# Final MoE combine: prefetching expert output pairs into idle buffers over two DMA queues, and moving the output store

A Trainium2 kernel in raw Bass, reviewed for correctness before it was run.

## The reference

~~~python
import numpy as np
import jax
import jax.numpy as jnp
def _softmax(x, axis=-1):
    return jax.nn.softmax(x, axis=axis)
def _gelu(x):
    return jax.nn.gelu(x, approximate=True)
def _silu(x):
    return jax.nn.silu(x)
def _sigmoid(x):
    return jax.nn.sigmoid(x)
def _layernorm(x, axis=-1, eps=1e-05):
    m = jnp.mean(x, axis=axis, keepdims=True)
    v = jnp.var(x, axis=axis, keepdims=True)
    return (x - m) / jnp.sqrt(v + eps)
def _scatter_add(tgt, idx, src, axis=0):
    return tgt.at[idx].add(src)
def _segment_sum(src, seg, n):
    return jax.ops.segment_sum(src, seg, n)
kernel_name = 'mk_gnn_ffn_d2_gnn_r16_655976'
def setup_inputs(seed: int=0):
    np.random.seed(seed)
    _w = jnp.asarray
    def _rec_inputs():
        import jax
        import jax.numpy as jnp
        _gk = jax.random.key(seed)
        x = -0.0003713 + 1 * jax.random.normal(jax.random.fold_in(_gk, 1), (3125, 256), jnp.float32)
        _s = jax.random.randint(jax.random.fold_in(_gk, 2), (25000,), 0, 3125, jnp.int32)
        _d = jax.random.randint(jax.random.fold_in(_gk, 3), (25000,), 0, 3125, jnp.int32)
        _loop = jnp.arange(3125, dtype=jnp.int32)
        src = jnp.concatenate([_s, _d, _loop])
        dst = jnp.concatenate([_d, _s, _loop])
        _o = jnp.argsort(dst, stable=True)
        src = src[_o]
        dst = dst[_o]
        edge_type_4 = jax.random.randint(jax.random.fold_in(_gk, 13), (53125,), 0, 4, jnp.int32)
        return (x, src, dst, edge_type_4)
    x, src, dst, edge_type_4 = _rec_inputs()
    def _L0_gnn_setup():
        import jax, jax.numpy as jnp
        import numpy as np
        N = 3125
        E = 50000
        IN_F = 256
        OUT_F = 64
        NHEAD = 4
        ALPHA = 0.2
        def _gat_forward(x, W, a_l, a_r, edge):
            n = x.shape[0]
            row, col = (edge[0], edge[1])
            h = (x @ W).reshape(n, NHEAD, OUT_F)
            hl = jnp.sum(a_l * h, axis=-1)
            hr = jnp.sum(a_r * h, axis=-1)
            e = jax.nn.leaky_relu(hl[row] + hr[col], negative_slope=ALPHA)
            e_max = jax.ops.segment_max(e, row, num_segments=n)
            e_max = jnp.where(jnp.isfinite(e_max), e_max, 0.0)
            ee = jnp.exp(e - e_max[row])
            denom = jax.ops.segment_sum(ee, row, num_segments=n)
            att = ee / denom[row]
            msg = att[:, :, None] * h[col]
            out_h = jax.ops.segment_sum(msg, row, num_segments=n)
            return out_h.reshape(n, NHEAD * OUT_F)
        key = jax.random.key(seed)
        k1, k2, k3, k4, k5 = jax.random.split(key, 5)
        x = jax.random.normal(k1, (N, IN_F), dtype=jnp.float32)
        edge = jax.random.randint(k2, (2, E), 0, N, dtype=jnp.int32)
        stdv_W = float(np.sqrt(6.0 / (IN_F + OUT_F * NHEAD)))
        W = jax.random.uniform(k3, (IN_F, OUT_F * NHEAD), jnp.float32, -stdv_W, stdv_W)
        stdv_a = float(np.sqrt(6.0 / (NHEAD + OUT_F)))
        a_l = jax.random.uniform(k4, (1, NHEAD, OUT_F), jnp.float32, -stdv_a, stdv_a)
        a_r = jax.random.uniform(k5, (1, NHEAD, OUT_F), jnp.float32, -stdv_a, stdv_a)
        return {'x': x, 'edge': edge, 'W': W, 'a_l': a_l, 'a_r': a_r}
    _L0_gnn_all = _L0_gnn_setup()
    _L0_gnn_in = {k: v for k, v in _L0_gnn_all.items() if k in ('W', 'a_l', 'a_r')}
    del _L0_gnn_all
    def _L0_ffn_setup():
        import jax, jax.numpy as jnp
        import numpy as np
        B, S, D = (8, 256, 256)
        H = 4 * D
        CAPACITY = 0.5
        key = jax.random.key(seed)
        ks = jax.random.split(key, 6)
        x = jax.random.normal(ks[0], (B, S, D), dtype=jnp.float32)
        attention_mask = jnp.zeros((B, 1, 1, S), dtype=jnp.float32)
        wr = jax.random.normal(ks[1], (D, 1), dtype=jnp.float32) * 0.02
        br = jnp.zeros((1,), dtype=jnp.float32)
        w1 = jax.random.normal(ks[2], (D, H), dtype=jnp.float32) * 0.02
        b1 = jnp.zeros((H,), dtype=jnp.float32)
        w2 = jax.random.normal(ks[3], (H, D), dtype=jnp.float32) * 0.02
        b2 = jnp.zeros((D,), dtype=jnp.float32)
        return {'x': x, 'attention_mask': attention_mask, 'wr': wr, 'br': br, 'w1': w1, 'b1': b1, 'w2': w2, 'b2': b2}
    _L0_ffn_all = _L0_ffn_setup()
    _L0_ffn_in = {k: v for k, v in _L0_ffn_all.items() if k in ('attention_mask', 'wr', 'br', 'w1', 'b1', 'w2', 'b2')}
    del _L0_ffn_all
    def _L1_gnn_setup():
        import jax, jax.numpy as jnp
        import numpy as np
        N_NODES = 3125
        N_EDGES = 25000
        D_IN = 256
        D_OUT = 256
        N_REL = 4
        key = jax.random.key(seed)
        ks = jax.random.split(key, 7)
        x = jax.random.normal(ks[0], (N_NODES, D_IN), dtype=jnp.float32)
        src = jax.random.randint(ks[1], (N_EDGES,), 0, N_NODES, dtype=jnp.int32)
        dst = jax.random.randint(ks[2], (N_EDGES,), 0, N_NODES, dtype=jnp.int32)
        edge_type = jax.random.randint(ks[3], (N_EDGES,), 0, N_REL, dtype=jnp.int32)
        scale_in = 1.0 / np.sqrt(D_IN)
        self_W = jax.random.uniform(ks[4], (D_IN, D_OUT), dtype=jnp.float32, minval=-scale_in, maxval=scale_in)
        self_b = jax.random.uniform(ks[5], (D_OUT,), dtype=jnp.float32, minval=-scale_in, maxval=scale_in)
        rel_W = jax.random.uniform(ks[6], (N_REL, D_IN, D_OUT), dtype=jnp.float32, minval=-scale_in, maxval=scale_in)
        return {'x': x, 'src': src, 'dst': dst, 'edge_type': edge_type, 'self_W': self_W, 'self_b': self_b, 'rel_W': rel_W}
    _L1_gnn_all = _L1_gnn_setup()
    _L1_gnn_in = {k: v for k, v in _L1_gnn_all.items() if k in ('self_W', 'self_b', 'rel_W')}
    del _L1_gnn_all
    def _L1_ffn_setup():
        import jax, jax.numpy as jnp
        import numpy as np
        NUM_EXPERTS = 8
        TOP_K = 2
        B, S, D = (8, 512, 256)
        def _moe(tokens, router_w, w1, b1, w2, b2):
            N = tokens.shape[0]
            E = router_w.shape[0]
            logits = tokens.astype(jnp.float32) @ router_w.astype(jnp.float32).T
            probs = jax.nn.softmax(logits, axis=-1)
            rw, re = jax.lax.top_k(probs, TOP_K)
            if TOP_K > 1:
                rw = rw / jnp.maximum(rw.sum(-1, keepdims=True), 1e-12)
            rw = rw.astype(tokens.dtype)
            combine = jnp.zeros((N, E), tokens.dtype).at[jnp.arange(N)[:, None], re].set(rw)
            out = tokens
            for e in range(E):
                h = jax.nn.gelu(tokens @ w1[e] + b1[e], approximate=False)
                y = h @ w2[e] + b2[e]
                out = out + combine[:, e:e + 1] * y
            return out
        key = jax.random.key(seed)
        ks = jax.random.split(key, 4)
        scale = 1.0 / np.sqrt(D).astype(np.float32)
        return {'input_embeddings': jax.random.normal(ks[0], (B, S, D), jnp.float32), 'router_w': jax.random.normal(ks[1], (NUM_EXPERTS, D), jnp.float32) * scale, 'w1': jax.random.normal(ks[2], (NUM_EXPERTS, D, D), jnp.float32) * scale, 'b1': jnp.zeros((NUM_EXPERTS, D), jnp.float32), 'w2': jax.random.normal(ks[3], (NUM_EXPERTS, D, D), jnp.float32) * scale, 'b2': jnp.zeros((NUM_EXPERTS, D), jnp.float32)}
    _L1_ffn_all = _L1_ffn_setup()
    _L1_ffn_in = {k: v for k, v in _L1_ffn_all.items() if k in ('router_w', 'w1', 'b1', 'w2', 'b2')}
    del _L1_ffn_all
    return {'x': x, 'src': src, 'dst': dst, 'edge_type_4': edge_type_4, 'L0_gnn_W': _L0_gnn_in['W'], 'L0_gnn_a_l': _L0_gnn_in['a_l'], 'L0_gnn_a_r': _L0_gnn_in['a_r'], 'L0_ffn_attention_mask': _L0_ffn_in['attention_mask'], 'L0_ffn_wr': _L0_ffn_in['wr'], 'L0_ffn_br': _L0_ffn_in['br'], 'L0_ffn_w1': _L0_ffn_in['w1'], 'L0_ffn_b1': _L0_ffn_in['b1'], 'L0_ffn_w2': _L0_ffn_in['w2'], 'L0_ffn_b2': _L0_ffn_in['b2'], 'L1_gnn_self_W': _L1_gnn_in['self_W'], 'L1_gnn_self_b': _L1_gnn_in['self_b'], 'L1_gnn_rel_W': _L1_gnn_in['rel_W'], 'L1_ffn_router_w': _L1_ffn_in['router_w'], 'L1_ffn_w1': _L1_ffn_in['w1'], 'L1_ffn_b1': _L1_ffn_in['b1'], 'L1_ffn_w2': _L1_ffn_in['w2'], 'L1_ffn_b2': _L1_ffn_in['b2']}
def reference(x, src, dst, edge_type_4, L0_gnn_W, L0_gnn_a_l, L0_gnn_a_r, L0_ffn_attention_mask, L0_ffn_wr, L0_ffn_br, L0_ffn_w1, L0_ffn_b1, L0_ffn_w2, L0_ffn_b2, L1_gnn_self_W, L1_gnn_self_b, L1_gnn_rel_W, L1_ffn_router_w, L1_ffn_w1, L1_ffn_b1, L1_ffn_w2, L1_ffn_b2):
    import jax
    import jax.numpy as jnp
    def _L0_gnn_ref(x, edge, W, a_l, a_r):
        import jax, jax.numpy as jnp
        import numpy as np
        N = 3125
        E = 50000
        IN_F = 256
        OUT_F = 64
        NHEAD = 4
        ALPHA = 0.2
        def _gat_forward(x, W, a_l, a_r, edge):
            n = x.shape[0]
            row, col = (edge[0], edge[1])
            h = (x @ W).reshape(n, NHEAD, OUT_F)
            hl = jnp.sum(a_l * h, axis=-1)
            hr = jnp.sum(a_r * h, axis=-1)
            e = jax.nn.leaky_relu(hl[row] + hr[col], negative_slope=ALPHA)
            e_max = jax.ops.segment_max(e, row, num_segments=n)
            e_max = jnp.where(jnp.isfinite(e_max), e_max, 0.0)
            ee = jnp.exp(e - e_max[row])
            denom = jax.ops.segment_sum(ee, row, num_segments=n)
            att = ee / denom[row]
            msg = att[:, :, None] * h[col]
            out_h = jax.ops.segment_sum(msg, row, num_segments=n)
            return out_h.reshape(n, NHEAD * OUT_F)
        return _gat_forward(x, W, a_l, a_r, edge)
    def _L0_ffn_ref(x, attention_mask, wr, br, w1, b1, w2, b2):
        import jax, jax.numpy as jnp
        import numpy as np
        B, S, D = (8, 256, 256)
        H = 4 * D
        CAPACITY = 0.5
        b, s, d = x.shape
        weights = (jnp.einsum('bsd,do->bso', x, wr) + br)[..., 0]
        k = max(1, int(CAPACITY * s))
        kk = k - 1 if k > 1 else 1
        _, idx = jax.lax.top_k(weights, k)
        sel_idx = idx[:, :kk]
        sel = jnp.take_along_axis(x, sel_idx[:, :, None], axis=1)
        h = jax.nn.gelu(jnp.einsum('bkd,dh->bkh', sel, w1) + b1)
        y = jnp.einsum('bkh,hd->bkd', h, w2) + b2
        w_sel = jnp.take_along_axis(weights, sel_idx, axis=1)
        y = y * w_sel[..., None]
        batch_idx = jnp.arange(b)[:, None]
        processed = jnp.zeros_like(x).at[batch_idx, sel_idx].set(y)
        return processed + x
    def _L1_gnn_ref(x, src, dst, edge_type, self_W, self_b, rel_W):
        import jax, jax.numpy as jnp
        import numpy as np
        N_NODES = 3125
        N_EDGES = 25000
        D_IN = 256
        D_OUT = 256
        N_REL = 4
        num_nodes = x.shape[0]
        x_src = x[src]
        msgs = jnp.zeros((src.shape[0], D_OUT), dtype=x.dtype)
        for r in range(N_REL):
            mask = (edge_type == r)[:, None]
            msgs = jnp.where(mask, x_src @ rel_W[r], msgs)
        agg = jax.ops.segment_sum(msgs, dst, num_segments=num_nodes)
        deg = jax.ops.segment_sum(jnp.ones_like(dst, dtype=x.dtype), dst, num_segments=num_nodes)
        deg = jnp.clip(deg, 1.0, None)[:, None]
        return jax.nn.relu(x @ self_W + self_b + agg / deg)
    def _L1_ffn_ref(input_embeddings, router_w, w1, b1, w2, b2):
        import jax, jax.numpy as jnp
        import numpy as np
        NUM_EXPERTS = 8
        TOP_K = 2
        B, S, D = (8, 512, 256)
        def _moe(tokens, router_w, w1, b1, w2, b2):
            N = tokens.shape[0]
            E = router_w.shape[0]
            logits = tokens.astype(jnp.float32) @ router_w.astype(jnp.float32).T
            probs = jax.nn.softmax(logits, axis=-1)
            rw, re = jax.lax.top_k(probs, TOP_K)
            if TOP_K > 1:
                rw = rw / jnp.maximum(rw.sum(-1, keepdims=True), 1e-12)
            rw = rw.astype(tokens.dtype)
            combine = jnp.zeros((N, E), tokens.dtype).at[jnp.arange(N)[:, None], re].set(rw)
            out = tokens
            for e in range(E):
                h = jax.nn.gelu(tokens @ w1[e] + b1[e], approximate=False)
                y = h @ w2[e] + b2[e]
                out = out + combine[:, e:e + 1] * y
            return out
        b, s, d = input_embeddings.shape
        tokens = input_embeddings.reshape(b * s, d)
        return _moe(tokens, router_w, w1, b1, w2, b2).reshape(b, s, d)
    edge_index = jnp.stack([src, dst])
    x = x + _L0_gnn_ref(_layernorm(x, axis=-1), edge_index, L0_gnn_W, L0_gnn_a_l, L0_gnn_a_r)
    x = x + _L0_ffn_ref(_layernorm(x, axis=-1)[None], L0_ffn_attention_mask, L0_ffn_wr, L0_ffn_br, L0_ffn_w1, L0_ffn_b1, L0_ffn_w2, L0_ffn_b2)[0]
    x = x + _L1_gnn_ref(_layernorm(x, axis=-1), src, dst, edge_type_4, L1_gnn_self_W, L1_gnn_self_b, L1_gnn_rel_W)
    x = x + _L1_ffn_ref(_layernorm(x, axis=-1)[None], L1_ffn_router_w, L1_ffn_w1, L1_ffn_b1, L1_ffn_w2, L1_ffn_b2)[0]
    return x
_drawn_inputs = setup_inputs
def setup_inputs(seed=0):
    import zlib
    import numpy as np
    out = dict(_drawn_inputs(seed))
    spreads = {'L0_ffn_b1': (0.0, 0.8),
     'L0_ffn_b2': (0.0, 0.541),
     'L1_ffn_b1': (0.0, 0.475),
     'L1_ffn_b2': (0.0, 0.336)}
    factors = {'L0_ffn_wr': 3.177, 'L0_ffn_w1': 3.824, 'L0_ffn_w2': 3.382, 'L1_gnn_self_b': 3.544}
    for name, (base, spread) in spreads.items():
        noise = np.random.default_rng([zlib.crc32(name.encode()), seed]).standard_normal(out[name].shape)
        drawn = base * np.exp(spread * noise) if base else spread * noise
        out[name] = jnp.asarray(drawn.astype(out[name].dtype))
    for name, factor in factors.items():
        out[name] = (out[name] * factor).astype(out[name].dtype)
    return out
~~~

## The kernel before

This version passed the check below.

Parts that the change does not touch are left out, as marked.

~~~python
from contextlib import ExitStack
import concourse.bass as bass
from concourse import mybir
ALU = mybir.AluOpType
ACT = mybir.ActivationFunctionType
AX = mybir.AxisListType.X
F32 = mybir.dt.float32
F16 = mybir.dt.float16
BF16 = mybir.dt.bfloat16
I32 = mybir.dt.int32
U16 = mybir.dt.uint16
ENG = mybir.EngineType
RMAX = bass.bass_isa.ReduceOp.max
N = 3125
E = 53125
D = 256
NP = 125
NT = N // NP
EC = E // NP
HEADS = 4
HD = D // HEADS
REL = 4
HID = 4 * D
HC = HID // 128
EXP = 8
TOPK = 1561
EPS = 1e-5
SLOPE = 0.2
PAIR = 256
PAIRS = (E + NT * (PAIR - 1)) // PAIR
COLS = 2 * PAIRS
GRP = 8
GROUPS = COLS // GRP
QUADS = GRP // 2
RING = 2 * GRP
TURNS = GROUPS // 2
SORT_N = 17
SORT_STEPS = EC // SORT_N
CHUNKS = ((0, 5), (5, 9), (9, 13), (13, 17))
BY_ACT, BY_DVE = 12, 14
AW = 260
U5 = 5
SETS = NT // U5
SPLIT = ((0, 375), (375, 250))
BIG = 12582912.0
LOW = 2048
MOE_TILES = (2 * N + EXP * 127) // 128
MOE_BODY = 14
MOE_HALF = MOE_BODY // 2
MOE_TURNS = MOE_TILES // MOE_BODY
W1B = 2 * D + D + 2
KTH = 32
assert GROUPS * GRP == COLS and TURNS * 2 == GROUPS and SORT_STEPS * SORT_N == EC
assert MOE_TURNS * MOE_BODY == MOE_TILES and 2 * SORT_STEPS < GROUPS
class Steps:
    def __init__(self):
        self.n = 0
    def up(self):
        self.n += 1
        return 1
class Floor:
    def __init__(self, nc, at):
        self.nc, self.at = nc, at
    def tile(self, name, shape, dt=F32):
# ... lines 65 to 69 left out
        assert self.at <= 229344, (name, self.at)
        return t
def build(nc, x, src, dst, etype, W, a_l, a_r, wr, br, w1, b1, w2, b2,
          self_W, self_b, rel_W, router, mw1, mb1, mw2, mb2, out):
    ctx = ExitStack()
    sem = lambda name: ctx.enter_context(nc.semaphore(name))
    sems = lambda name, n: [sem(f"{name}_{k}") for k in range(n)]
    ps = ctx.enter_context(nc.psum_tensor("ps", [128, 8, 512], F32))
    h_tab = nc.dram_tensor("h_tab", [N, AW], F32, kind="Internal").ap()
    y_tab = nc.dram_tensor("y_tab", [REL * N, D], F32, kind="Internal").ap()
    w_tab = nc.dram_tensor("w_tab", [N], F32, kind="Internal").ap()
    xn_tab = nc.dram_tensor("xn_tab", [N, D], F32, kind="Internal").ap()
    y_nodes = nc.dram_tensor("y_nodes", [2 * N + MOE_TILES * 128, D], F32, kind="Internal").ap()
    base = Floor(nc, 16512)
    ident, ones, before, upto, lower, iota_n = (base.tile(n, [128, 128]) for n in ("ident", "ones", "before", "upto", "lower", "iota_n"))
    iota_c, iota_r = base.tile("iota_c", [128, COLS], F16), base.tile("iota_r", [128, 128], F16)
    zeros_e = base.tile("zeros_e", [128, EC], F16)
    xa = base.tile("xa", [NP, NT, D])
    acc = base.tile("acc", [NP, NT * AW])
    acc3 = acc[:, :].rearrange("p (t c) -> p t c", c=AW)
    gath = base.tile("gath", [128, RING, AW])
    hot = base.tile("hot", [128, RING, NP])
    stats = base.tile("stats", [NP, NT, 6])
    first_root = base.tile("first_root", [1, 1])
    mean, var, tmp25, rstd, nmr = (base.tile(n, [NP, NT]) for n in ("mean", "var", "tmp25", "rstd", "nmr"))
    xs = base.tile("xs", [NP, U5, D])
    xt = base.tile("xt", [128, U5, 2, NP])
    local = {g: base.tile(f"local_{g}", [128, COLS]) for g in "ab"}
    index = {g: base.tile(f"index_{g}", [128, COLS], I32) for g in "ab"}
    acc_at = {g: base.tile(f"acc_at_{g}", [1, PAIRS], I32) for g in "ab"}
    hl_at = {g: base.tile(f"hl_at_{g}", [1, PAIRS], I32) for g in "ab"}
    hl_parts = base.tile("hl_parts", [NP, NT * 3 * HEADS], BF16)
    gmax = base.tile("gmax", [128, HEADS])
    keys = {g: base.tile(f"key_{g}", [NP, EC], I32) for g in "ab"}
    type_i = base.tile("type_i", [NP, EC], I32)
    low = Floor(nc, base.at)
    w_cat = low.tile("w_cat", [128, 2, 264])
    w_t = low.tile("w_t", [128, 2, D])
    a_bd = low.tile("a_bd", [128, 2, 8])
    hbuf = low.tile("hbuf", [NP, U5, AW])
    hrl = low.tile("hrl", [128, NT, 2 * HEADS])
    hl_r = low.tile("hl_r", [NP, NT, HEADS])
    gm = low.tile("gm", [128, HEADS])
    plan = {g: low.tile(f"plan_{g}", [NP, 4, EC]) for g in "ab"}
    cnt, offs = (low.tile(n, [NP, NT]) for n in ("cnt", "offs"))
    tot = low.tile("tot", [NT, 4])
    starts = low.tile("starts", [NT, NT])
    reach = low.tile("reach", [NT, PAIRS])
    pair_tile = low.tile("pair_tile", [1, PAIRS])
    key_f, tile_f, pos, tmp_e, oth_f = (low.tile(n, [NP, EC]) for n in ("key_f", "tile_f", "pos", "tmp_e", "oth_f"))
    in_tile = low.tile("in_tile", [NP, NT, EC], F16)
    hi_s = low.tile("hi_s", [128, COLS])
    hot_c = low.tile("hot_c", [NP, SORT_N, COLS], F16)
    hot_r = low.tile("hot_r", [NP, SORT_N, 128], F16)
    pay = low.tile("pay", [NP, 2, SORT_N, 128], F16)
    hot_t = low.tile("hot_t", [NP, 2, GRP, 128], BF16)
    hle = low.tile("hle", [128, 2, GRP * HEADS])
    score = low.tile("score", [128, 2, 2, GRP * HEADS])
    expo = low.tile("expo", [128, 2, GRP * HEADS])
    mid = Floor(nc, base.at)
    wide = mid.tile("wide", [128, NT * D])
    self_s = mid.tile("self_s", [128, 2, D])
    sb_s = mid.tile("sb_s", [NP, D])
    moe_at = mid.at
    rel_s = mid.tile("rel_s", [128, 2, REL, D])
    ybuf_at = mid.at
    hid = mid.tile("hid", [128, HC, U5 * NP])
    w1_s = mid.tile("w1_s", [128, 2, HID])
    w2_s = mid.tile("w2_s", [128, HC, D])
    b1_s = mid.tile("b1_s", [128, HC])
    b2_s, wr_s = mid.tile("b2_s", [NP, D]), mid.tile("wr_s", [NP, D])
    br_s = mid.tile("br_s", [NP, 1])
    w_turned = mid.tile("w_turned", [NT, NP])
    w_dot, w_col, gate = (mid.tile(n, [NP, NT]) for n in ("w_dot", "w_col", "gate"))
    w_all = mid.tile("w_all", [NP, N])
    junk_d = mid.tile("junk_d", [NP, D])
    above = mid.tile("above", [NP, NT, 3])
    junk = mid.tile("junk", [NP, N], BF16)
    same = mid.tile("same", [NP, NP])
    dinv = mid.tile("dinv", [NP, NT, HEADS])
    xn_t = wide[:, 0:2 * N].rearrange("p (k n) -> p k n", k=2)
    xb = wide[0:NP, :].rearrange("p (t d) -> p t d", d=D)
    ybuf = Floor(nc, ybuf_at).tile("ybuf", [NP, U5, REL, D])
    end = Floor(nc, moe_at)
    w1b = end.tile("w1b", [128, EXP, W1B])
    mw2_s = end.tile("mw2_s", [128, EXP * 2 * D])
    r_s = end.tile("r_s", [EXP, D])
    r_t = end.tile("r_t", [128, 2, EXP])
    logit, prob, comb, sel, place, top, order = (
        end.tile(n, [NP, NT, EXP]) for n in ("logit", "prob", "comb", "sel", "place", "top", "order"))
    s1, s2 = (end.tile(n, [NP, NT]) for n in ("s1", "s2"))
    tile_id, row_id = end.tile("tile_id", [NP, 2, NT]), end.tile("row_id", [NP, 1])
    node_f, kth, empty, dump, dest_f = (end.tile(n, [128, MOE_TILES]) for n in ("node_f", "kth", "empty", "dump", "dest_f"))
    dest_i, node_i = (end.tile(n, [128, MOE_TILES], I32) for n in ("dest_i", "node_i"))
    cnt_e, offs_e = (end.tile(n, [NP, EXP]) for n in ("cnt_e", "offs_e"))
    tot_e = end.tile("tot_e", [EXP, 3])
    starts_e = end.tile("starts_e", [EXP, EXP])
    reach_e = end.tile("reach_e", [EXP, MOE_TILES])
    tile_e = end.tile("tile_e", [1, MOE_TILES])
    at_w1, at_w2 = (end.tile(n, [1, MOE_TILES], I32) for n in ("at_w1", "at_w2"))
    slot, slot_row, slot_col, coef = (end.tile(n, [NP, 2, NT]) for n in ("slot", "slot_row", "slot_col", "coef"))
    w1_now = end.tile("w1_now", [128, 2, 2, D])
    y_buf = end.tile("y_buf", [128, MOE_BODY, D])
    free = hot[:, :, :].rearrange("p s n -> p (s n)")
    x_t, hid_e = (free[:, j * 512:(j + 1) * 512].rearrange("p (b k n) -> p b k n", b=2, k=2) for j in range(2))
    hot_er = acc[:, 0:NT * 128].bitcast(F16).rearrange("p (j r) -> p j r", r=128)
    hot_ec = wide[0:NP, 0:2 * NT * MOE_TILES].bitcast(F16).rearrange("p (k t v c) -> p k t v c", k=2, v=2, c=MOE_TILES)
    w1_flat = w1b[:, :, :].rearrange("p e n -> p (e n)")
    vector_step, scalar_step, pool_step = sem("vector_step"), sem("scalar_step"), sem("pool_step")
# ... lines 179 to 210 left out
    routed, route_made = sem("routed"), sem("route_made")
    er_col, er_tile, er_row, er_hot, nodes_made = (sem(n) for n in ("er_col", "er_tile", "er_row", "er_hot", "nodes_made"))
    moe_ready = sem("moe_ready")
    turned, first_done, second_done, gelu_e, rows_in, staged, y_done = (
        sem(n) for n in ("turned", "first_done", "second_done", "gelu_e", "rows_in", "staged", "y_done"))
    y_put = sems("y_put", MOE_BODY)
    y_in, combined, out_stored = sems("y_in", U5), sem("combined"), sem("out_stored")
    ring = lambda k: (k % 2) * GRP
    matrix = lambda m: m.rearrange("(k p) n -> p k n", p=128)
    flat = lambda tile, t: tile[:, t, :]
    acc_cols = lambda t, n: acc[:, t * AW:t * AW + n]
    rows3 = lambda tile: tile.rearrange("p (s h) -> p s h", h=HEADS)
    b8 = lambda tile: tile[:, :].unsqueeze(2).to_broadcast([NP, NT, EXP])
    spread = lambda v, n: v.unsqueeze(len(v.shape)).to_broadcast([*v.shape, n])
    TURN = {"h": 0, "ffn": NT, "rel": 2 * NT, "self": 3 * NT, "moe": 4 * NT}
    def offsets(engine, table, at, n, top_value):
        return nc.values_load_multi_w_load_instructions(
            table[0:1, at:at + n], engines=[engine], min_val=0, max_val=top_value,
            skip_runtime_bounds_check_because="the tile or expert is the minimum of a count and the last one")[1]
    def setup_pool(p):
# ... lines 231 to 239 left out
        p.memset(hrl[:, :, :], -3.0e38).then_inc(pool_ready, 1)
        p.memset(acc[:, :], 0.0).then_inc(pool_ready, 1)
    def setup_sync(s):
        ev = lambda v: v.rearrange("(p c) -> p c", c=EC)
# ... lines 244 to 248 left out
        for h in range(HEADS):
            for k, a in ((0, a_r), (4, a_l)):
                s.dma_start(a_bd[(h % 2) * HD:(h % 2 + 1) * HD, h // 2, k + h:k + h + 1],
                            a[0, h, :].rearrange("(d o) -> d o", o=1)).then_inc(a_in, 16)
        s.dma_start(xa[:, :, :], x.rearrange("(t p) d -> p t d", p=NP)).then_inc(x_in, 16)
    def count_tiles(v, g):
        v.tensor_copy(key_f[:, :], keys[g][:, :]).then_inc(vector_step, vn.up())
# ... lines 256 to 331 left out
    def h_scalar(a):
# ... lines 333 to 338 left out
        for step in range(NT + 2):
            t = step
            if t < NT:
                if t >= U5:
                    a.wait_ge(x_turned, t - U5 + 1)
                a.activation(xs[:, t % U5, :], flat(xa, t), ACT.Identity, bias=nmr[:, t:t + 1], scale=rstd[:, t:t + 1]).then_inc(x_normed, 1)
            t = step - 1
            if 0 <= t < NT:
# ... lines 347 to 394 left out
    def rows_hot_step(v, g, i, c):
# ... lines 396 to 398 left out
        if n <= 0:
            return
        if i:
            v.wait_ge(weighed[g], per * (i - 1) + c + 1)
# ... lines 403 to 424 left out
    def weigh_step(a, g, i, c):
# ... lines 426 to 428 left out
        if lo >= hi:
            return
        a.wait_ge(rows_hot[g], per * i + c + 1)
        if i:
# ... lines 433 to 478 left out
    def front_vector(v):
# ... lines 480 to 486 left out
        for t in range(NT):
            ins = v.bn_stats(stats[:, t, :], flat(xa, t))
        ins.then_inc(vector_step, vn.up())
        v.wait_ge(vector_step, vn.n)
# ... lines 491 to 539 left out
    def gather_group(p, k, table, width, g, turn):
        for half in range(2):
            if turn >= 2:
                p.wait_ge(summed[g], QUADS * (turn - 2) + 2 * (half + 1))
            for s in range(half * 4, half * 4 + 4):
                col = k * GRP + s
                p.indirect_dma_start(gath[:, ring(k) + s, 0:width], None, table,
                                     bass.IndirectOffsetOnAxis(ap=index[g][:, col:col + 1], axis=0)
                                     ).then_inc(s_gath[ring(k) + s], 16)
    def attention_pool(p):
# ... lines 550 to 552 left out
        for u in range(U5):
            p.wait_ge(rows_stored[u], 16 * SETS)
        for k in range(GROUPS):
            gather_group(p, k, h_tab, AW, "a", k)
# ... lines 557 to 562 left out
    def add_pair(v, g, q, offset, width):
        v.wait_ge(summed[g], q + 1)
        if q:
            v.wait_ge(added[g], q)
        at = acc[:, bass.ds(offset, width)]
        v.tensor_tensor(at, at, ps[0:NP, 4 + q % 2, 0:width], ALU.add).then_inc(added[g], 1)
    def sum_pair(t, g, k, j, width):
# ... lines 570 to 572 left out
        for e in range(2):
            s = ring(k) + 2 * j + e
            ins = t.matmul(ps[0:NP, 4 + q % 2, 0:width], hot[:, s, :], gath[:, s, 0:width], start=(e == 0), stop=(e == 1))
        ins.then_inc(summed[g], 1)
    def attention_vector(v):
# ... lines 578 to 580 left out
        for k in range(GROUPS + 1):
            late, lo = k - 1, ring(k - 1)
            sort = k < 2 * SORT_STEPS
            first = hot_steps(v, "b", k // 2, 2 * (k % 2)) if sort else iter(())
            second = hot_steps(v, "b", k // 2, 2 * (k % 2) + 1) if sort else iter(())
            if late >= 0:
                g = late % 2
                v.wait_ge(picked, late + 1)
                v.tensor_reduce(hle[:, g, :], ps[:, 2 + g, 0:GRP * 12].rearrange("p (s c) -> p s c", c=3), AX, ALU.add).then_inc(pick_summed, 1)
                next(first, None)
                v.wait_ge(pick_summed, late + 1)
                v.tensor_tensor(rows3(score[:, g, 1, :]), rows3(hle[:, g, :]), hr_max, ALU.add)
                for s in range(lo, lo + GRP):
                    v.wait_ge(s_gath[s], 16 * (late // 2 + 1))
                v.tensor_tensor(rows3(score[:, g, 0, :]), rows3(hle[:, g, :]), gath[:, lo:lo + GRP, D:AW], ALU.add).then_inc(vector_step, vn.up())
                next(first, None)
                v.wait_ge(vector_step, vn.n)
                v.scalar_tensor_tensor(score[:, g, :, :], score[:, g, :, :], SLOPE, score[:, g, :, :], ALU.mult, ALU.max).then_inc(vector_step, vn.up())
                next(first, None)
                v.wait_ge(vector_step, vn.n)
                v.tensor_tensor(expo[:, g, :], score[:, g, 0, :], score[:, g, 1, :], ALU.subtract).then_inc(scored, 1)
            if k < GROUPS:
                one_hots(v, k, "a", hot_ready)
            if late >= 0:
                v.wait_ge(exp_done, late + 1)
                for a in (lo, lo + 4):
                    rows = gath[:, a:a + 4, 0:D].rearrange("p s (h d) -> p s h d", h=HEADS)
                    v.tensor_tensor(rows, rows, gath[:, a:a + 4, D:AW].unsqueeze(3).to_broadcast([128, 4, HEADS, HD]), ALU.mult
                                    ).then_inc(rows_weighed, 1)
                at = offsets(ENG.DVE, acc_at["a"], QUADS * late, QUADS, (NT - 1) * AW)
            for _ in first:
                pass
            if late >= 0:
# ... lines 614 to 625 left out
    def attention_scalar(a):
        for k in range(GROUPS + 1):
            late, lo = k - 1, ring(k - 1)
            if late >= 0:
                a.wait_ge(scored, late + 1)
                a.activation(gath[:, lo:lo + GRP, D:AW], rows3(expo[:, late % 2, :]), ACT.Exp).then_inc(exp_done, 1)
            if k < GROUPS:
                for half in range(2):
# ... lines 634 to 692 left out
    def ffn_pool(p):
        for i in range(SETS):
            at = slice(i * U5, (i + 1) * U5)
            p.wait_ge(acc_normed, i + 1)
            p.tensor_tensor(xa[:, at, :], xa[:, at, :], acc3[:, at, 0:D], ALU.add).then_inc(x1_made, 1)
        for t in range(NT):
            p.wait_ge(x_normed, TURN["ffn"] + t + 1)
            p.tensor_tensor(flat(xa, t), flat(xa, t), xs[:, t % U5, :], ALU.add).then_inc(x_added, 1)
    def ffn_vector(v):
        v.wait_ge(added["a"], PAIRS)
# ... lines 703 to 705 left out
        v.wait_ge(vector_step, vn.n)
        for i in range(SETS + 1):
            at = slice(i * U5, (i + 1) * U5)
            if i < SETS:
                rows = acc3[:, at, 0:D].rearrange("p t (h d) -> p t h d", h=HEADS)
                v.tensor_tensor(rows, rows, dinv[:, at, :].unsqueeze(3).to_broadcast([NP, U5, HEADS, HD]), ALU.mult).then_inc(acc_normed, 1)
            if i:
                v.wait_ge(x1_made, i)
                for t in range((i - 1) * U5, i * U5):
                    ins = v.bn_stats(stats[:, t, :], flat(xa, t))
        ins.then_inc(vector_step, vn.up())
        v.wait_ge(vector_step, vn.n)
# ... lines 718 to 720 left out
        for step in range(NT + 1):
            t = step
            if t < NT:
                if t >= U5:
                    v.wait_ge(x_turned, TURN["ffn"] + t - U5 + 1)
                    v.wait_ge(x_added, t - U5 + 1)
                    v.wait_ge(dotted, t - U5 + 1)
                v.tensor_scalar(xs[:, t % U5, :], flat(xa, t), rstd[:, t:t + 1], nmr[:, t:t + 1], ALU.mult, ALU.add).then_inc(x_normed, 1)
            t = step - 1
            if t >= 0:
# ... lines 731 to 757 left out
        for t in range(NT):
            ins = v.scalar_tensor_tensor(flat(xa, t), b2_s[:, :], gate[:, t:t + 1], flat(xa, t), ALU.mult, ALU.add)
        ins.then_inc(vector_step, vn.up())
        v.wait_ge(vector_step, vn.n)
        for i in range(SETS):
            for t in range(i * U5, (i + 1) * U5):
                v.wait_ge(ffn_copied, t + 1)
                v.scalar_tensor_tensor(flat(xa, t), acc_cols(t, D), gate[:, t:t + 1], flat(xa, t), ALU.mult, ALU.add).then_inc(x2_made, 1)
            for t in range(i * U5, (i + 1) * U5):
                v.wait_ge(x2_made, t + 1)
                ins = v.bn_stats(stats[:, t, :], flat(xa, t))
        ins.then_inc(vector_step, vn.up())
        v.wait_ge(vector_step, vn.n)
        norm_factors_vector(v, 3)
        v.wait_ge(norm_ready, 3)
    def ffn_scalar(a):
# ... lines 774 to 777 left out
        a.wait_ge(ffn_in, 16 * 6)
        for i in range(SETS):
            for c in range(HC):
                for half, (lo, n) in enumerate(SPLIT):
# ... lines 782 to 795 left out
    def ffn_tensor(t_eng):
# ... lines 797 to 801 left out
        t_eng.wait_ge(ffn_in, 16 * 6)
        for i in range(SETS):
            for c in range(HC):
                for half, (lo, n) in enumerate(SPLIT):
# ... lines 806 to 824 left out
    def norm_tile(v, t, stage):
        if t >= U5:
            v.wait_ge(x_turned, TURN[stage] + t - U5 + 1)
        v.tensor_scalar(xs[:, t % U5, :], flat(xa, t), rstd[:, t:t + 1], nmr[:, t:t + 1], ALU.mult, ALU.add).then_inc(x_normed, 1)
    def table_vector(v):
        for t in range(NT):
            norm_tile(v, t, "rel")
    def table_pool(p):
        p.wait_ge(x2_made, NT)
        p.memset(acc[:, :], 0.0).then_inc(pool_ready, 1)
        p.memset(gath[:, :, D:AW], 1.0).then_inc(pool_ready, 1)
    def table_tensor(t_eng):
        t_eng.wait_ge(rel_in, 16 * 6)
# ... lines 838 to 852 left out
    def table_scalar(a):
        for step in range(NT + 1):
# ... lines 855 to 861 left out
            if t >= 0:
                b = 2 + 2 * (t % 2)
                a.wait_ge(y_made, t + 1)
                if t >= U5:
                    a.wait_ge(rows_stored[t % U5], 16 * (SETS + t // U5))
                a.copy(ybuf[:, t % U5, :, :].rearrange("p (a r) d -> p a (r d)", a=2), ps[0:NP, b:b + 2, :]).then_inc(y_copied, 1)
    def table_sync(s):
        y_rows = y_tab.rearrange("(r n) d -> n r d", r=REL)
        for t in range(NT):
            s.wait_ge(y_copied, t + 1)
            s.dma_start(y_rows[t * NP:(t + 1) * NP, :, :], ybuf[:, t % U5, :, :]).then_inc(rows_stored[t % U5], 16)
    def relation_sync(s):
        bcast = lambda row, k: row.rearrange("(o d) -> o d", o=1).to_broadcast([k, row.shape[0]])
        for u in range(U5):
            s.wait_ge(rows_stored[u], 16 * 2 * SETS)
        s.dma_start(r_s[:, :], router).then_inc(moe_in, 16)
        for e in range(EXP):
# ... lines 879 to 884 left out
    MOE_IN = 16 * (1 + 3 * EXP + 2)
    def relation_pool(p):
        for u in range(U5):
            p.wait_ge(rows_stored[u], 16 * 2 * SETS)
        p.wait_ge(slots_ready, 2)
        for k in range(GROUPS):
            gather_group(p, k, y_tab, D, "b", k)
    def relation_vector(v):
# ... lines 893 to 895 left out
        for i in range(TURNS):
# ... lines 897 to 899 left out
            if i < NT:
                v.wait_ge(x_turned, TURN["self"] + i)
                v.tensor_scalar(xs[:, 0, :], flat(xa, i), rstd[:, i:i + 1], nmr[:, i:i + 1], ALU.mult, ALU.add).then_inc(x_normed, 1)
            for j in range(QUADS):
                add_pair(v, "b", 2 * QUADS * i + j, at[j], D + 1)
            if i < NT:
                v.wait_ge(self_made, i + 1)
                v.tensor_tensor(flat(xb, i), ps[0:NP, 1, 0:D], sb_s[:, :], ALU.add).then_inc(self_added, 1)
            for j in range(QUADS, 2 * QUADS):
                add_pair(v, "b", 2 * QUADS * i + j, at[j], D + 1)
# ... lines 910 to 938 left out
    def route_pool(p):
        p.iota(order[:, :, :], [[0, NT], [-1, EXP]], base=EXP, channel_multiplier=0, allow_small_or_imprecise_dtypes=True)
        p.iota(tile_id[:, :, :], [[KTH, 2], [1, NT]], base=0, channel_multiplier=0, allow_small_or_imprecise_dtypes=True)
        p.iota(dump[:, :], [[128, MOE_TILES]], base=2 * N + 2, channel_multiplier=1, allow_small_or_imprecise_dtypes=True)
        p.iota(row_id[:, :], [[1, 1]], base=1, channel_multiplier=1, allow_small_or_imprecise_dtypes=True).then_inc(pool_ready, 1)
        for t in range(NT):
            p.wait_ge(third_relu, t + 1)
            p.tensor_tensor(flat(xa, t), flat(xa, t), flat(xb, t), ALU.add).then_inc(x3_made, 1)
        for t in range(NT):
            p.wait_ge(x_normed, TURN["moe"] + t + 1)
            p.tensor_tensor(flat(xa, t), flat(xa, t), xs[:, t % U5, :], ALU.add).then_inc(x_added, 1)
        for k in range(2):
            p.wait_ge(er_col, k + 1)
            p.tensor_tensor(hot_ec[:, k, :, 1, :], hot_ec[:, k, :, 0, :], spread(tile_id[:, k, :], MOE_TILES), ALU.mult).then_inc(er_tile, 1)
    def route_scalar(a):
        a.wait_ge(rs_turned, 1)
        a.copy(r_t[:, :, :], ps[:, 0, 0:2 * EXP].rearrange("p (k e) -> p k e", k=2)).then_inc(rt_copied, 1)
        for t in range(NT):
            a.wait_ge(third_summed, t + 1)
            a.activation(flat(xb, t), flat(xb, t), ACT.Relu).then_inc(third_relu, 1)
        norm_factors_scalar(a, 4)
        for step in range(NT + 1):
# ... lines 961 to 975 left out
    def route_tensor(t_eng):
# ... lines 977 to 999 left out
        t_eng.wait_ge(routed, 3)
        t_eng.matmul(ps[0:1, 4, 0:MOE_TILES], ones[0:EXP, 0:1], reach_e[:, :], start=True, stop=True).then_inc(route_made, 1)
        for k in range(2):
            t_eng.wait_ge(er_hot, k + 1)
            t_eng.wait_ge(er_row, k + 1)
            for t in range(NT):
                ins = t_eng.matmul(ps[:, 6, 0:2 * MOE_TILES], hot_er[:, k * NT + t, :], hot_ec[:, k, t, :, :].rearrange("p v c -> p (v c)"),
                                   start=(k == 0 and t == 0), stop=(k == 1 and t == NT - 1))
        ins.then_inc(nodes_made, 1)
    def route_sync(s):
        s.wait_ge(norm_ready, 4)
        for u in range(U5):
            s.dma_start(y_nodes[u:u + 1, 0:16], xs[0:1, u, 0:16]).then_inc(rows_stored[u], 16)
        for t in range(NT):
            s.wait_ge(x_normed, TURN["moe"] + t + 1)
            s.dma_start(xn_tab[t * NP:(t + 1) * NP, :], xs[:, t % U5, :]).then_inc(rows_stored[t % U5], 16)
    def route_vector(v):
# ... lines 1017 to 1022 left out
        for step in range(NT + U5):
            t = step
            if t < NT:
                v.scalar_tensor_tensor(flat(xb, t), acc_cols(t, D), s2[:, t:t + 1], flat(xb, t), ALU.mult, ALU.add).then_inc(third_summed, 1)
            t = step - U5
            if t >= 0:
                v.wait_ge(x3_made, t + 1)
                ins = v.bn_stats(stats[:, t, :], flat(xa, t))
        ins.then_inc(vector_step, vn.up())
        v.wait_ge(vector_step, vn.n)
        norm_factors_vector(v, 4)
        v.wait_ge(norm_ready, 4)
        for t in range(NT):
            if t >= U5:
                v.wait_ge(x_added, NT + t - U5 + 1)
            v.wait_ge(rows_stored[t % U5], 16 * (2 * SETS + 1 + t // U5))
            norm_tile(v, t, "moe")
        v.wait_ge(logit_copied, NT)
# ... lines 1041 to 1086 left out
        v.wait_ge(vector_step, vn.n)
        v.tensor_scalar(reach_e[:, :], iota_c[0:EXP, 0:MOE_TILES], tot_e[:, 2:3], None, ALU.is_ge).then_inc(routed, 1)
        v.wait_ge(route_made, 3)
        v.tensor_scalar(offs_e[:, :], ps[0:NP, 7, 0:EXP], -1.0, None, ALU.add).then_inc(vector_step, vn.up())
# ... lines 1091 to 1094 left out
        v.wait_ge(route_made, 4)
        v.tensor_scalar(tile_e[:, :], ps[0:1, 4, 0:MOE_TILES], float(EXP - 1), None, ALU.min).then_inc(vector_step, vn.up())
        v.wait_ge(vector_step, vn.n)
        v.tensor_scalar(at_w1[:, :], tile_e[:, :], float(W1B), None, ALU.mult)
# ... lines 1099 to 1112 left out
        for k in range(2):
            v.tensor_tensor(hot_ec[:, k, :, 0, :], iota_r[0:NP, 0:MOE_TILES].unsqueeze(1).to_broadcast([NP, NT, MOE_TILES]),
                            spread(slot_col[:, k, :], MOE_TILES), ALU.is_equal).then_inc(er_col, 1)
        for k in range(2):
            v.tensor_tensor(hot_er[:, k * NT:(k + 1) * NT, :], iota_r[0:NP, :].unsqueeze(1).to_broadcast([NP, NT, 128]),
# ... lines 1118 to 1121 left out
        v.wait_ge(vector_step, vn.n)
        v.tensor_reduce(coef[:, 1, :], sel[:, :, :], AX, ALU.add)
        v.tensor_tensor(comb[:, :, :], comb[:, :, :], sel[:, :, :], ALU.subtract).then_inc(vector_step, vn.up())
        v.wait_ge(vector_step, vn.n)
        v.tensor_reduce(coef[:, 0, :], comb[:, :, :], AX, ALU.add)
        v.wait_ge(nodes_made, 1)
        tiles, rows = ps[:, 6, MOE_TILES:2 * MOE_TILES], ps[:, 6, 0:MOE_TILES]
        v.tensor_scalar(kth[:, :], tiles, float(KTH), None, ALU.is_ge).then_inc(vector_step, vn.up())
        v.wait_ge(vector_step, vn.n)
        v.scalar_tensor_tensor(node_f[:, :], kth[:, :], -float(KTH), tiles, ALU.mult, ALU.add).then_inc(vector_step, vn.up())
        v.wait_ge(vector_step, vn.n)
        v.scalar_tensor_tensor(node_f[:, :], node_f[:, :], float(NP), rows, ALU.mult, ALU.add).then_inc(vector_step, vn.up())
# ... lines 1134 to 1142 left out
    def moe_pool(p):
        p.wait_ge(moe_ready, 1)
        for u in range(U5):
            p.wait_ge(rows_stored[u], 16 * (3 * SETS + 1))
        def gather_x(u):
            if u >= MOE_BODY:
                p.wait_ge(turned, u - MOE_BODY + 1)
            p.indirect_dma_start(gath[:, u % MOE_BODY, 0:D], None, xn_tab,
                                 bass.IndirectOffsetOnAxis(ap=node_i[:, u:u + 1], axis=0)).then_inc(s_gath[u % MOE_BODY], 16)
        for u in range(MOE_BODY):
            gather_x(u)
        for u in range(MOE_TILES):
            p.wait_ge(y_done, u + 1)
            p.indirect_dma_start(y_nodes, bass.IndirectOffsetOnAxis(ap=dest_i[:, u:u + 1], axis=0),
                                 y_buf[:, u % MOE_BODY, :], None).then_inc(y_put[u % MOE_BODY], 16)
            if u + MOE_BODY < MOE_TILES:
                gather_x(u + MOE_BODY)
    def moe_gathered(u):
        uses = 2 * TURNS + u // MOE_BODY + 1
        return 16 * uses
    def moe_tensor(t):
        t.wait_ge(moe_ready, 1)
        for step in range(MOE_TILES + 2):
            u = step
            if u < MOE_TILES:
                t.wait_ge(s_gath[u % MOE_BODY], moe_gathered(u))
                if u >= 2:
                    t.wait_ge(rows_in, u - 1)
                for k in range(2):
                    ins = t.transpose(ps[:, u % 2, k * 128:(k + 1) * 128], gath[:, u % MOE_BODY, k * 128:(k + 1) * 128], ident[:, :])
                ins.then_inc(turned, 1)
            u = step - 1
            if 0 <= u < MOE_TILES:
                t.wait_ge(rows_in, u + 1)
                t.wait_ge(staged, u + 1)
# ... lines 1178 to 1184 left out
            u = step - 2
            if u >= 0:
                if u % MOE_BODY == 0:
                    w2_at = offsets(ENG.PE, at_w2, u, MOE_BODY, (EXP - 1) * 2 * D)
                t.wait_ge(gelu_e, u + 1)
                if u >= 2:
                    t.wait_ge(y_done, u - 1)
                for c in range(2):
                    ins = t.matmul(ps[:, 4 + u % 2, 0:D], hid_e[:, u % 2, c, :], mw2_s[:, bass.ds(w2_at[u % MOE_BODY] + c * D, D)],
                                   start=(c == 0), stop=(c == 1))
                ins.then_inc(second_done, 1)
    def moe_vector(v):
        v.wait_ge(moe_in, MOE_IN)
        at = {}
        for step in range(MOE_TILES + 2):
            u = step
            if u < MOE_TILES:
                if u % MOE_BODY == 0:
                    at[u // MOE_BODY] = offsets(ENG.DVE, at_w1, u, MOE_BODY, (EXP - 1) * W1B)
                if u >= 2:
                    v.wait_ge(first_done, u - 1)
                w1_at = at[u // MOE_BODY][u % MOE_BODY]
                v.tensor_copy(w1_now[:, u % 2, :, :].rearrange("p k n -> p (k n)"), w1_flat[:, bass.ds(w1_at, 2 * D)]).then_inc(staged, 1)
                v.wait_ge(turned, u + 1)
                v.tensor_copy(x_t[:, u % 2, :, :].rearrange("p k n -> p (k n)"), ps[:, u % 2, 0:256]).then_inc(rows_in, 1)
            u = step - 2
            if u >= 0:
                v.wait_ge(second_done, u + 1)
                if u >= MOE_BODY:
                    v.wait_ge(y_put[u % MOE_BODY], 16 * (u // MOE_BODY))
                w1_at = at[u // MOE_BODY][u % MOE_BODY]
                v.tensor_tensor(y_buf[:, u % MOE_BODY, :], ps[:, 4 + u % 2, 0:D], w1_flat[:, bass.ds(w1_at + 2 * D, D)], ALU.add).then_inc(y_done, 1)
    def moe_scalar(a):
        a.wait_ge(moe_ready, 1)
        a.wait_ge(moe_in, MOE_IN)
        for u in range(MOE_TILES):
            if u % MOE_BODY == 0:
                b_at = offsets(ENG.Activation, at_w1, u, MOE_BODY, (EXP - 1) * W1B)
            a.wait_ge(first_done, u + 1)
            if u >= 2:
                a.wait_ge(second_done, u - 1)
            for c in range(2):
                ins = a.activation(hid_e[:, u % 2, c, :], ps[:, 2 + u % 2, c * 128:(c + 1) * 128], ACT.Gelu,
                                   bias=w1_flat[:, bass.ds(b_at[u % MOE_BODY] + 3 * D + c, 1)])
            ins.then_inc(gelu_e, 1)
    def combine_sync(s):
        y_rows = y_nodes[0:2 * N, :].rearrange("(t p k) d -> p t k d", p=NP, k=2)
        s.wait_ge(turned, MOE_TILES)
        for u in range(MOE_BODY):
            s.wait_ge(y_put[u], 16 * MOE_TURNS)
        for t in range(NT):
            if t >= U5:
                s.wait_ge(combined, 2 * (t - U5 + 1))
            u = t % U5
            s.dma_start(gath[0:NP, 2 * u:2 * u + 2, 0:D], y_rows[:, t, :, :]).then_inc(y_in[u], 16)
        s.wait_ge(out_stored, 16 * SETS)
    def combine_vector(v):
        v.wait_ge(x_added, 2 * NT)
        for t in range(NT):
            u = t % U5
            v.wait_ge(y_in[u], 16 * (t // U5 + 1))
            for k in range(2):
                if k:
                    v.wait_ge(combined, 2 * t + 1)
                v.scalar_tensor_tensor(flat(xa, t), gath[0:NP, 2 * u + k, 0:D], coef[:, k, t:t + 1], flat(xa, t), ALU.mult, ALU.add
                                       ).then_inc(combined, 1)
    def combine_scalar(a):
        out_rows = out.rearrange("(t p) d -> p t d", p=NP)
        for i in range(SETS):
            at = slice(i * U5, (i + 1) * U5)
            a.wait_ge(combined, 2 * U5 * (i + 1))
            a.dma_start(out_rows[:, at, :], xa[:, at, :]).then_inc(out_stored, 16)
    with ctx, nc.Block() as block:
        @block.sync
        def _(s):
            setup_sync(s)
            h_sync(s)
            ffn_sync(s)
            table_sync(s)
            relation_sync(s)
            route_sync(s)
            combine_sync(s)
        @block.gpsimd
        def _(p):
            setup_pool(p)
            sort_a_pool(p)
            attention_pool(p)
            ffn_pool(p)
            table_pool(p)
            relation_pool(p)
            route_pool(p)
            moe_pool(p)
        @block.vector
        def _(v):
            front_vector(v)
            attention_vector(v)
            ffn_vector(v)
            table_vector(v)
            relation_vector(v)
            route_vector(v)
            moe_vector(v)
            combine_vector(v)
        @block.scalar
        def _(a):
            front_scalar(a)
            attention_scalar(a)
            ffn_scalar(a)
            table_scalar(a)
            relation_scalar(a)
            route_scalar(a)
            moe_scalar(a)
            combine_scalar(a)
        @block.tensor
        def _(t):
            front_tensor(t)
            attention_tensor(t)
            ffn_tensor(t)
# ... lines 1302 to 1305 left out
_INS = ["x", "src", "dst", "edge_type_4", "L0_gnn_W", "L0_gnn_a_l", "L0_gnn_a_r", "L0_ffn_wr", "L0_ffn_br",
        "L0_ffn_w1", "L0_ffn_b1", "L0_ffn_w2", "L0_ffn_b2", "L1_gnn_self_W", "L1_gnn_self_b", "L1_gnn_rel_W",
        "L1_ffn_router_w", "L1_ffn_w1", "L1_ffn_b1", "L1_ffn_w2", "L1_ffn_b2"]
def kernel(**inputs):
# ... lines 1310 to 1315 left out
    for name in _INS:
        a = _np.ascontiguousarray(inputs[name])
        arrays[f"in_{name}"] = a
        args.append(nc.dram_tensor(f"in_{name}", a.shape, _mybir.dt.from_np(a.dtype), kind="ExternalInput").ap())
    args.append(nc.dram_tensor("out_0", (N, D), F32, kind="ExternalOutput").ap())
    build(nc, *args)
    r = _run(nc, [arrays], core_ids=[0])
    return r.results[0]["out_0"]
~~~

## The change

The combine stage reads back two expert rows per node and adds them, weighted, into `xa`. Instead of cycling five pairs of `gath` slots under back-pressure from `combined`, every one of the 25 tiles gets its own landing place in memory that is idle by then: `acc`, `wide` and the two spare `gath` slots. The loads can then all be issued at once, even tiles from the sync queue and odd tiles from the scalar queue. Each 125-partition transfer is split into 112 and 13 partitions so that it spreads over more DMA engines, and the output stores move to sync with the same split.

~~~diff
--- before.py
+++ after.py
@@ -1226,35 +1226,43 @@
             for c in range(2):
                 ins = a.activation(hid_e[:, u % 2, c, :], ps[:, 2 + u % 2, c * 128:(c + 1) * 128], ACT.Gelu,
                                    bias=w1_flat[:, bass.ds(b_at[u % MOE_BODY] + 3 * D + c, 1)])
             ins.then_inc(gelu_e, 1)
+    SPANS = (slice(0, 112), slice(112, NP))
+    def pair_rows(t):
+        if t < 12:
+            return acc[:, t * 2 * D:(t + 1) * 2 * D].rearrange("p (k d) -> p k d", k=2)
+        if t < 24:
+            return wide[0:NP, (t - 12) * 2 * D:(t - 11) * 2 * D].rearrange("p (k d) -> p k d", k=2)
+        return gath[0:NP, MOE_BODY:MOE_BODY + 2, 0:D]
+    def combine_loads(eng, first):
+        y_rows = y_nodes[0:2 * N, :].rearrange("(t p k) d -> p t k d", p=NP, k=2)
+        for u in range(MOE_BODY):
+            eng.wait_ge(y_put[u], 16 * MOE_TURNS)
+        for t in range(first, NT, 2):
+            for at in SPANS:
+                eng.dma_start(pair_rows(t)[at], y_rows[at, t, :, :]).then_inc(y_in[t % U5], 16)
     def combine_sync(s):
-        y_rows = y_nodes[0:2 * N, :].rearrange("(t p k) d -> p t k d", p=NP, k=2)
-        s.wait_ge(turned, MOE_TILES)
-        for u in range(MOE_BODY):
-            s.wait_ge(y_put[u], 16 * MOE_TURNS)
-        for t in range(NT):
-            if t >= U5:
-                s.wait_ge(combined, 2 * (t - U5 + 1))
-            u = t % U5
-            s.dma_start(gath[0:NP, 2 * u:2 * u + 2, 0:D], y_rows[:, t, :, :]).then_inc(y_in[u], 16)
-        s.wait_ge(out_stored, 16 * SETS)
+        out_rows = out.rearrange("(t p) d -> p t d", p=NP)
+        s.wait_ge(nodes_made, 1)
+        combine_loads(s, 0)
+        for i in range(SETS):
+            tiles = slice(i * U5, (i + 1) * U5)
+            s.wait_ge(combined, 2 * U5 * (i + 1))
+            for at in SPANS:
+                s.dma_start(out_rows[at, tiles, :], xa[at, tiles, :]).then_inc(out_stored, 16)
+        s.wait_ge(out_stored, 16 * 2 * SETS)
     def combine_vector(v):
         v.wait_ge(x_added, 2 * NT)
         for t in range(NT):
-            u = t % U5
-            v.wait_ge(y_in[u], 16 * (t // U5 + 1))
+            v.wait_ge(y_in[t % U5], 32 * (t // U5 + 1))
             for k in range(2):
                 if k:
                     v.wait_ge(combined, 2 * t + 1)
-                v.scalar_tensor_tensor(flat(xa, t), gath[0:NP, 2 * u + k, 0:D], coef[:, k, t:t + 1], flat(xa, t), ALU.mult, ALU.add
+                v.scalar_tensor_tensor(flat(xa, t), pair_rows(t)[:, k, :], coef[:, k, t:t + 1], flat(xa, t), ALU.mult, ALU.add
                                        ).then_inc(combined, 1)
     def combine_scalar(a):
-        out_rows = out.rearrange("(t p) d -> p t d", p=NP)
-        for i in range(SETS):
-            at = slice(i * U5, (i + 1) * U5)
-            a.wait_ge(combined, 2 * U5 * (i + 1))
-            a.dma_start(out_rows[:, at, :], xa[:, at, :]).then_inc(out_stored, 16)
+        combine_loads(a, 1)
     with ctx, nc.Block() as block:
         @block.sync
         def _(s):
             setup_sync(s)
~~~

## The check

The check is the build for the chip, then a run in the instruction-level simulator with its race detector on. The run must end, and the outputs must be finite and agree with the reference within bounds. The ways it can end:

A. it passes
B. a data race: two accesses to the same memory (SBUF, PSUM or DRAM) that nothing orders, a PSUM bank conflict among them
C. a semaphore race: a wait that different increments can meet, or an increment or clear that is not ordered with a wait and can change what the wait sees
D. deadlock or hang: instructions wait on each other for ever, whether the build finds the cycle, the simulator stops, or the run times out
E. NaN or inf turns up in an output or on the way
F. wrong values: finite, but they differ from the reference by more than the check allows
G. a read of memory that was never written or still holds another tile's data, or an access out of bounds
H. the build refuses the kernel: no space, an operand or instruction that the hardware rules do not allow, or a check of the builder such as low-precision accumulation
I. the chip stops the program with an error

## The review, before the run

**Landing space.** `acc` has 25·260 = 6500 columns and tiles 0–11 use 12·512 = 6144. `wide` has 6400 columns and tiles 12–23 use 6144. Tile 24 takes `gath` slots 14 and 15 of 16. The 25 places are disjoint, so dropping the wait on `combined` is sound for the buffers. `end` starts at `moe_at`, past `wide`, `self_s` and `sb_s`, so no MoE weight or index is overwritten.

**Old contents.** `acc` last holds `hot_er` and `wide` last holds `hot_ec`, both read by the matmuls that raise `nodes_made`.
- Sync waits `nodes_made` directly.
- Scalar does not, but `moe_scalar` waits `moe_ready`. Both queues also wait every `y_put`, which follows `y_done` from vector, after vector's own `v.wait_ge(nodes_made, 1)`. That is ordered.
- `gath` slots 14 and 15 are outside the MoE ring of 14, and their last readers are the relation matmuls, long finished. Removing the wait on `turned` is therefore safe.

**DRAM source.** MOE_TILES = 7266 // 128 = 56, so each `y_put` slot receives four scatters, 64 in all. `eng.wait_ge(y_put[u], 16 * MOE_TURNS)` waits for the full total on both engines. Safe.

**Stores.** `combined` is raised only by vector, two per tile, and sync waits 10·(i+1). `out_stored` gets 10 DMAs and is waited only at its total of 160. Safe.

**Shapes and progress.** `pair_rows(t)[at]` is [112 or 13, 2, 256], as is `y_rows[at, t, :, :]`, all fp32. The arithmetic of the combine is unchanged. No cycle of waits appears: the loads need only earlier stages, vector needs the loads, and the stores need vector.

**`y_in`, the least trusted place.** There are still only five semaphores, indexed `y_in[t % U5]`. In the old code tile t+5 was not issued until `s.wait_ge(combined, 2 * (t - U5 + 1))` had passed, so each semaphore had one DMA in flight and every threshold named that DMA. The new `combine_loads` has no wait inside its loop.

`y_in[0]` now serves tiles 0, 5, 10, 15 and 20, two DMAs of 16 each, ten in flight at once. Tiles 0, 10 and 20 are on sync; tiles 5 and 15 are on scalar, because adding five flips the parity.

Vector's first wait is `v.wait_ge(y_in[0], 32)`. It is meant to be met by both spans of tile 0. It can equally be met by:
- both spans of tile 5, since nothing orders the scalar queue against the sync queue;
- one span of each tile;
- partial counts from several DMAs, since engines post their share separately.

Vector would then read `acc[:, 0:512]` while tile 0 is still landing. The intermediate waits at 64, 96 and 128 have the same weakness on all five semaphores. Only the last one, 160, equals the total and is unambiguous.

Same-queue issue would not rescue it. The Trainium skill's page "DMA: Bandwidth & Descriptors" says that completion is not FIFO per issuing engine, and that two in-flight DMAs sharing a semaphore can pass a wait before the earlier one has landed. It asks for one semaphore per in-flight slot.

The kernel respects this elsewhere: `s_gath`, `y_put` and `rows_stored` are each throttled to one transfer per slot, while `moe_in`, `ffn_in` and `out_stored` are waited only at totals. Tile 0 is issued earlier than tile 5, so a plain simulated timeline would probably give right values. The race detector should object to the wait itself. It might instead report the unordered write and read of `acc`.

A 13%, B 13%, C 66%, D 1%, E 1%, F 2%, G 2%, H 2%, I 0%.

Forecast: C.

## The result

The version failed with a semaphore race.

~~~text
SemaphoreRace: DVE (I-13737) waits for semaphore $231 y_in_0 >= 32, which can be met by SP (I-408) (incremented it to 16), SP (I-409) (incremented it to 32) and also by SP (I-409) (incremented it to 32), Activation (I-17892) (incremented it to 48): on hardware the wait may pass after either.
~~~

## The repair

A later version passed the same check. Against the failing version:

~~~diff
--- before.py
+++ after.py
@@ -208,19 +208,19 @@
     rs_turned, rt_copied = sem("rs_turned"), sem("rt_copied")
     third_summed, third_relu, x3_made = sem("third_summed"), sem("third_relu"), sem("x3_made")
     logit_made, logit_copied, logit_ready, prob_exp = (sem(n) for n in ("logit_made", "logit_copied", "logit_ready", "prob_exp"))
     routed, route_made = sem("routed"), sem("route_made")
     er_col, er_tile, er_row, er_hot, nodes_made = (sem(n) for n in ("er_col", "er_tile", "er_row", "er_hot", "nodes_made"))
     moe_ready = sem("moe_ready")
     turned, first_done, second_done, gelu_e, rows_in, staged, y_done = (
         sem(n) for n in ("turned", "first_done", "second_done", "gelu_e", "rows_in", "staged", "y_done"))
     y_put = sems("y_put", MOE_BODY)
-    y_in, combined, out_stored = sems("y_in", U5), sem("combined"), sem("out_stored")
+    y_in, combined, out_stored = sems("y_in", SETS), sem("combined"), sem("out_stored")
     ring = lambda k: (k % 2) * GRP
     matrix = lambda m: m.rearrange("(k p) n -> p k n", p=128)
     flat = lambda tile, t: tile[:, t, :]
     acc_cols = lambda t, n: acc[:, t * AW:t * AW + n]
     rows3 = lambda tile: tile.rearrange("p (s h) -> p s h", h=HEADS)
     b8 = lambda tile: tile[:, :].unsqueeze(2).to_broadcast([NP, NT, EXP])
     spread = lambda v, n: v.unsqueeze(len(v.shape)).to_broadcast([*v.shape, n])
     TURN = {"h": 0, "ffn": NT, "rel": 2 * NT, "self": 3 * NT, "moe": 4 * NT}
     def offsets(engine, table, at, n, top_value):
@@ -1222,52 +1222,52 @@
                 b_at = offsets(ENG.Activation, at_w1, u, MOE_BODY, (EXP - 1) * W1B)
             a.wait_ge(first_done, u + 1)
             if u >= 2:
                 a.wait_ge(second_done, u - 1)
             for c in range(2):
                 ins = a.activation(hid_e[:, u % 2, c, :], ps[:, 2 + u % 2, c * 128:(c + 1) * 128], ACT.Gelu,
                                    bias=w1_flat[:, bass.ds(b_at[u % MOE_BODY] + 3 * D + c, 1)])
             ins.then_inc(gelu_e, 1)
     SPANS = (slice(0, 112), slice(112, NP))
-    def pair_rows(t):
-        if t < 12:
-            return acc[:, t * 2 * D:(t + 1) * 2 * D].rearrange("p (k d) -> p k d", k=2)
-        if t < 24:
-            return wide[0:NP, (t - 12) * 2 * D:(t - 11) * 2 * D].rearrange("p (k d) -> p k d", k=2)
-        return gath[0:NP, MOE_BODY:MOE_BODY + 2, 0:D]
-    def combine_loads(eng, first):
+    SET = U5 * 2 * D
+    set_rows = [m.rearrange("p (t k d) -> p t k d", t=U5, k=2) for m in (
+        acc[:, 0:SET], acc[:, SET:2 * SET], wide[0:NP, 0:SET], wide[0:NP, SET:2 * SET],
+        gath[:, :, :].rearrange("p s c -> p (s c)")[0:NP, 0:SET])]
+    def combine_loads(eng, sets):
         y_rows = y_nodes[0:2 * N, :].rearrange("(t p k) d -> p t k d", p=NP, k=2)
+        eng.wait_ge(turned, MOE_TILES)
         for u in range(MOE_BODY):
             eng.wait_ge(y_put[u], 16 * MOE_TURNS)
-        for t in range(first, NT, 2):
+        for i in sets:
             for at in SPANS:
-                eng.dma_start(pair_rows(t)[at], y_rows[at, t, :, :]).then_inc(y_in[t % U5], 16)
+                eng.dma_start(set_rows[i][at], y_rows[at, i * U5:(i + 1) * U5, :, :]).then_inc(y_in[i], 16)
     def combine_sync(s):
         out_rows = out.rearrange("(t p) d -> p t d", p=NP)
         s.wait_ge(nodes_made, 1)
-        combine_loads(s, 0)
+        combine_loads(s, (0, 2, 4))
         for i in range(SETS):
             tiles = slice(i * U5, (i + 1) * U5)
             s.wait_ge(combined, 2 * U5 * (i + 1))
             for at in SPANS:
                 s.dma_start(out_rows[at, tiles, :], xa[at, tiles, :]).then_inc(out_stored, 16)
         s.wait_ge(out_stored, 16 * 2 * SETS)
     def combine_vector(v):
         v.wait_ge(x_added, 2 * NT)
         for t in range(NT):
-            v.wait_ge(y_in[t % U5], 32 * (t // U5 + 1))
+            i, u = t // U5, t % U5
+            v.wait_ge(y_in[i], 32)
             for k in range(2):
                 if k:
                     v.wait_ge(combined, 2 * t + 1)
-                v.scalar_tensor_tensor(flat(xa, t), pair_rows(t)[:, k, :], coef[:, k, t:t + 1], flat(xa, t), ALU.mult, ALU.add
+                v.scalar_tensor_tensor(flat(xa, t), set_rows[i][:, u, k, :], coef[:, k, t:t + 1], flat(xa, t), ALU.mult, ALU.add
                                        ).then_inc(combined, 1)
     def combine_scalar(a):
-        combine_loads(a, 1)
+        combine_loads(a, (1, 3))
     with ctx, nc.Block() as block:
         @block.sync
         def _(s):
             setup_sync(s)
             h_sync(s)
             ffn_sync(s)
             table_sync(s)
             relation_sync(s)
             route_sync(s)
~~~

## Which parts matter

Each of these was run through the same check:

- only the part of the repair at lines 217 to 217 (from `y_in, combined, out_stored = sems("y_in", U5), sem("combined"), sem("o`) of the failing version: failed with a semaphore race, as before
- only the part of the repair at lines 1257 to 1257 (from `v.wait_ge(y_in[t % U5], 32 * (t // U5 + 1))`) of the failing version: failed with a semaphore race, as before
- the repair without its part at lines 217 to 217 (from `y_in, combined, out_stored = sems("y_in", U5), sem("combined"), sem("o`) of the failing version: passed the check

## Why

**The fault.** The new `combine_loads` issues every load with no wait inside its loop, and it ends each one with:

`eng.dma_start(pair_rows(t)[at], y_rows[at, t, :, :]).then_inc(y_in[t % U5], 16)`

There are five `y_in` semaphores for 25 tiles. `y_in[0]` therefore serves tiles 0, 5, 10, 15 and 20, with two spans of 16 each. That makes ten DMAs and a total of 160. The loop steps by 2, so tiles 0, 10 and 20 come from sync and tiles 5 and 15 come from scalar.

The vector engine waits with `v.wait_ge(y_in[t % U5], 32 * (t // U5 + 1))`. On `y_in[0]` the threshold 32 occurs only for t = 0. Any increments adding up to 32 satisfy it, whichever tiles they belong to.

The version before had one DMA in flight per semaphore, because `s.wait_ge(combined, 2 * (t - U5 + 1))` held tile t back until tile t-5 had been combined. Separate landing places made that wait needless for the buffers. It was also what gave each count its meaning.

**The message.** In the simulated order, SP I-408 brought `y_in_0` to 16, SP I-409 to 32 and Activation I-17892 to 48. The checker found that I-409 with I-17892 also gives 32. The second pair leaves out I-408. Sync issues a tile's two spans back to back, and its next DMA on `y_in[0]` belongs to tile 10, after tiles 2, 4, 6 and 8. The adjacent numbers and the counts 16 and 32 thus fit the two spans of tile 0. I-17892 must belong to tile 5 or tile 15, the only scalar tiles on `y_in[0]`; the message does not say which.

The second pair counts I-409 while leaving out I-408, so in this report the checker did not let a later DMA of one queue vouch for an earlier one.

**What the repair does.** Each DMA now carries one span of a whole set of five tiles and ends with `.then_inc(y_in[i], 16)`. Set i gets exactly two DMAs, both from one engine, for a total of 32. The vector waits `v.wait_ge(y_in[i], 32)`, which is that total. No other DMA adds to the semaphore, so the wait passes only when both spans have landed. This is a cure: the ambiguity is gone, not merely hidden from the checker.

The new loads and the new wait belong together. The run with line 1257 alone still failed, because the loads still mixed tiles on each semaphore. The new loads with the old thresholds would ask for 64 on a semaphore that ends at 32 and would hang (by arithmetic; not run).

**What has nothing to do with it.** `sems("y_in", SETS)` changes nothing: SETS = 25 // 5 = 5 = U5. That part alone failed, and the repair without it passed.

`set_rows` follows from loading by sets. Its fifth place is 2560 columns of `gath`, which reaches into the 14 slots of the MoE ring. The returned `eng.wait_ge(turned, MOE_TILES)` guards that reuse, not the semaphore. Whether that wait is needed beside the `y_put` waits was not run.

**A smaller repair (not run).** Keep `pair_rows`, raise `y_in[t // U5]` and wait for `160`, the total of a set's ten DMAs.

**Not settled.** The runs do not show whether the outputs would have been wrong, nor whether the later thresholds would each be reported. They also do not show whether sharing within a single queue would have been reported.

## On a chip

It could do harm on a chip: the vector could read `acc` before the 112-row span of tile 0 has landed and combine stale bytes into `xa`. The Trainium skill's page "DMA: Bandwidth & Descriptors" says completion is not FIFO per issuing engine and reports stale reads on trn2 when DMAs in flight shared a semaphore. By its rule for HWDGE, a 13-partition span, if it runs on 13 engines, would also add 3 counts at once, without waiting for any data; no chip run of this kernel is shown.

## The review in hindsight

The forecast was right, and so was the cause. The deciding step was to ask what the removed wait on `combined` had done besides protecting buffers: "each semaphore had one DMA in flight and every threshold named that DMA." From there the review counted who adds to `y_in[0]`, noticed that "adding five flips the parity", and so found two unordered queues behind one threshold.

Its list of ways to meet 32 includes "one span of each tile". That fits the pair the tool printed, one SP DMA with one Activation DMA, if I-17892 belongs to tile 5. It also saw that only the last threshold, 160, equals the total, which is the property the repair gives to every wait. Clearing the landing space, the DRAM source and the stores first left the semaphore as the one open question, and it kept the data race as a lesser chance because the detector might have reported `acc` first.

One supporting remark went further than the printed code: that `moe_in` and `ffn_in` are "waited only at totals" depends on increments in lines left out. The forecast did not rest on it.

## What to carry to other kernels

When a change removes back-pressure because each transfer now has its own buffer, check the completion semaphores separately from the buffers. For each wait, list every DMA that can have added to that semaphore by then, from all queues, and require that only the intended ones can reach the threshold. Check whether each wait asks for the total of all increments, or whether no later transfer on that semaphore can be issued before the wait for the earlier one has passed; an intermediate threshold over several DMAs in flight does not say which of them have landed. Order of issue, even on one queue, does not stand in for order of completion.
